# A change to a kernel

A Trainium2 kernel in Tile. Each change is traced through the code before it is run; then its result is given, and at the end why.

## The inputs

From the reference program:

~~~python
kernel_name = 'mk_perceiver_d1_seqx_r2_348fa1'
~~~

The reference program's inputs, by name, type and shape:

~~~text
x: float32 [32, 32, 512]
ctx_768: float32 [32, 257, 384]
L0_xattn_ln1_g: float32 [512]
L0_xattn_ln1_b: float32 [512]
L0_xattn_ln2_g: float32 [384]
L0_xattn_ln2_b: float32 [384]
L0_xattn_Wq: float32 [512, 512]
L0_xattn_bq: float32 [512]
L0_xattn_Wk: float32 [384, 512]
L0_xattn_bk: float32 [512]
L0_xattn_Wv: float32 [384, 512]
L0_xattn_bv: float32 [512]
L0_xattn_Wo: float32 [512, 512]
L0_xattn_bo: float32 [512]
L0_attn_Wq: float32 [512, 512]
L0_attn_bq: float32 [512]
L0_attn_Wk: float32 [512, 512]
L0_attn_bk: float32 [512]
L0_attn_Wv: float32 [512, 512]
L0_attn_bv: float32 [512]
L0_attn_Wo: float32 [512, 512]
L0_attn_bo: float32 [512]
L0_ffn_gate_w: float32 [8, 512]
L0_ffn_balance_bias: float32 [8]
L0_ffn_w1: float32 [8, 1024, 512]
L0_ffn_w2: float32 [8, 512, 1024]
~~~

## The kernel

This version passes the check below.

~~~python
from contextlib import ExitStack
import concourse.bass as bass
import concourse.tile as tile
from concourse import mybir
from concourse.bass import ts
from concourse.masks import make_identity
from concourse._compat import with_exitstack
F32 = mybir.dt.float32
AF = mybir.ActivationFunctionType
ALU = mybir.AluOpType
AX = mybir.AxisListType
PSUM = bass.MemoryType.PSUM
P = 128
EPS = 1e-5
T = 32
S = 257
NK = 256
D = 512
DC = 384
KD = D // P
KC = DC // P
HD = 32
NH = D // HD
NTT = 8
NE = 8
FF = 1024
KF = FF // P
XSCALE = D ** -0.5
ASCALE = HD ** -0.5
G1, B1, G2, B2, BQ, BK, BV, NCOL = 0, 4, 8, 11, 14, 18, 22, 26
RBO, RAQ, RAK, RAV, RAO, RBB, NROW = 0, 512, 1024, 1536, 2048, 2560, 2568
CCOS, CSIN, CTRI, NCON = 0, 32, 64, 128
@with_exitstack
def tile_perceiver_layer(
    ctx: ExitStack,
    tc: tile.TileContext,
    x: bass.AP,
    ctx_768: bass.AP,
    cols: bass.AP,
    rows: bass.AP,
    consts: bass.AP,
    xWq: bass.AP,
    xWkT: bass.AP,
    xWv: bass.AP,
    xWo: bass.AP,
    aWqT: bass.AP,
    aWkT: bass.AP,
    aWvT: bass.AP,
    aWoT: bass.AP,
    gateT: bass.AP,
    w1T: bass.AP,
    w2T: bass.AP,
    out: bass.AP,
):
    nc = tc.nc
    cpool = ctx.enter_context(tc.tile_pool(name="const", bufs=1))
    xpool = ctx.enter_context(tc.tile_pool(name="xres", bufs=1))
    spool = ctx.enter_context(tc.tile_pool(name="small", bufs=4))
    ewp = ctx.enter_context(tc.tile_pool(name="experts", bufs=3))
    ps = ctx.enter_context(tc.tile_pool(name="ps", bufs=4, space=PSUM))
    x_sb = xpool.tile([P, NTT, D], F32, name="x_sb")
    for t in range(NTT):
        nc.sync.dma_start(x_sb[:, t, :], x[ts(t, P), :])
    col = cpool.tile([P, NCOL], F32, name="col")
    nc.sync.dma_start(col, cols)
    con = cpool.tile([P, NCON], F32, name="con")
    nc.sync.dma_start(con, consts)
    gw = cpool.tile([P, KD, NE], F32, name="gw")
    nc.sync.dma_start(gw, gateT.rearrange("(k p) e -> p k e", p=P))
    ident = cpool.tile([P, P], F32, name="ident")
    make_identity(nc, ident)
    mhalf = cpool.tile([P, 16], F32, name="mhalf")
    nc.gpsimd.memset(mhalf, -0.5)
    def evac_scale_bias(i, o, src, scale, bias):
        if i % 2 == 0:
            nc.scalar.activation(o, src, AF.Identity, bias=bias, scale=scale)
        else:
            nc.vector.tensor_scalar(o, src, scale, bias, ALU.mult, ALU.add)
    def evac(i, o, src):
        if i % 2 == 0:
            nc.scalar.copy(o, src)
        else:
            nc.vector.tensor_copy(o, src)
    def rstd_of(mv, n):
        ve = spool.tile([P, n], F32, tag="ve", name="ve")
        nc.vector.tensor_scalar_add(ve, mv[:, :, 1], EPS)
        rs = spool.tile([P, n], F32, tag="rs", name="rs")
        nc.gpsimd.tensor_tensor(rs, ve, mhalf[:, :n], ALU.pow)
        return rs
    def stats_of(src, mv):
        st = spool.tile([P, nc.vector.BN_STATS_DIM], F32, tag="st", name="st")
        nc.vector.bn_stats(st, src)
        nc.vector.bn_aggr(mv, st)
    def normalize(o, src):
        mv = spool.tile([P, 1, 2], F32, tag="mv1", name="mv")
        stats_of(src, mv[:, 0, :])
        rs = rstd_of(mv, 1)
        nc.vector.tensor_scalar(
            o, src, mv[:, 0, 0:1], rs, ALU.subtract, ALU.mult
        )
    def load_expert(dst, src):
        for k in range(2):
            n = src.shape[0] // 2
            nc.gpsimd.dma_start(
                dst.rearrange("p (h r) -> p h r", h=2)[:, k, :].rearrange(
                    "p (k f) -> p k f", f=src.shape[1]
                ),
                src[ts(k, n), :].rearrange("(k p) f -> p k f", p=P),
            )
    def expert_weights(e):
        w1 = ewp.tile([P, KD * FF], F32, tag="ew", name="w1")
        load_expert(w1, w1T[e])
        w2 = ewp.tile([P, KF * D], F32, tag="ew", name="w2")
        load_expert(w2, w2T[e])
        return (
            w1.rearrange("p (k f) -> p k f", f=FF),
            w2.rearrange("p (k f) -> p k f", f=D),
        )
    with ExitStack() as attn:
        wp = attn.enter_context(tc.tile_pool(name="weights", bufs=4))
        rp = attn.enter_context(tc.tile_pool(name="rows", bufs=1))
        def load_weight(src, name):
            k, n = src.shape[0] // P, src.shape[1]
            w = wp.tile([P, KD, D], F32, tag="w", name=name)
            wv = w.rearrange("p k d -> p (k d)")[:, : k * n].rearrange(
                "p (k n) -> p k n", n=n
            )
            nc.scalar.dma_start(wv, src.rearrange("(k p) n -> p k n", p=P))
            return wv
        wq = load_weight(xWq, "wq")
        wkT = load_weight(xWkT, "wkT")
        wv = load_weight(xWv, "wv")
        wo = load_weight(xWo, "wo")
        row = rp.tile([P, NROW], F32, name="row")
        nc.scalar.dma_start(row, rows.broadcast_to([P, NROW]))
        with ExitStack() as xa:
            fm = xa.enter_context(tc.tile_pool(name="fm", bufs=2))
            qp = xa.enter_context(tc.tile_pool(name="qp", bufs=1))
            cx = xa.enter_context(tc.tile_pool(name="cx", bufs=2))
            wk = xa.enter_context(tc.tile_pool(name="xwork", bufs=2))
            ps2 = xa.enter_context(tc.tile_pool(name="psx", bufs=4, space=PSUM))
            q2T = qp.tile([P, KC, NTT * P], F32, name="q2T")
            qb = qp.tile([P, NTT], F32, name="qb")
            def load_ctx(g):
                n = cx.tile([P, 4, 2, DC], F32, tag="n", name="n")
                for b in range(4):
                    nc.sync.dma_start(
                        n[:, b],
                        ctx_768[4 * g + b, 0:NK, :].rearrange(
                            "(p c) d -> p c d", c=2
                        ),
                    )
                nl = cx.tile([P, DC], F32, tag="nl", name="nl")
                for b in range(4):
                    nc.sync.dma_start(
                        nl[ts(b, T), :],
                        ctx_768[4 * g + b, NK : NK + 1, :].broadcast_to([T, DC]),
                    )
                return n, nl
            loaded = {0: load_ctx(0), 1: load_ctx(1)}
            for h in range(2):
                x1T = fm.tile([P, KD, 4 * P], F32, tag="fm", name="x1T")
                for i in range(4):
                    t = 4 * h + i
                    y = wk.tile([P, D], F32, tag="y", bufs=3, name="y")
                    normalize(y, x_sb[:, t, :])
                    y2 = wk.tile([P, D], F32, tag="y", bufs=3, name="y2")
                    normalize(y2, y)
                    pt = ps2.tile([P, KD, P], F32, tag="pt", name="pt")
                    for k in range(KD):
                        nc.tensor.transpose(pt[:, k, :], y2[:, ts(k, P)], ident)
                    for k in range(KD):
                        evac_scale_bias(
                            k,
                            x1T[:, k, ts(i, P)],
                            pt[:, k, :],
                            col[:, G1 + k : G1 + k + 1],
                            col[:, B1 + k : B1 + k + 1],
                        )
                qT = fm.tile([P, KD, 4 * P], F32, tag="fm", name="qT")
                for e in range(KD):
                    pq = ps.tile([P, D], F32, tag="ps", name="pq")
                    for k in range(KD):
                        nc.tensor.matmul(
                            pq, wq[:, k, ts(e, P)], x1T[:, k, :],
                            start=(k == 0), stop=(k == KD - 1),
                        )
                    nc.scalar.activation(
                        qT[:, e, :], pq, AF.Identity,
                        bias=col[:, BQ + e : BQ + e + 1],
                    )
                for c in range(KC):
                    pq = ps.tile([P, D], F32, tag="ps", name="pq2")
                    for e in range(KD):
                        nc.tensor.matmul(
                            pq, wkT[:, e, ts(c, P)], qT[:, e, :],
                            start=(e == 0), stop=(e == KD - 1),
                        )
                    evac(c, q2T[:, c, ts(h, 4 * P)], pq)
                pb = ps.tile([P, D], F32, tag="ps", name="pb")
                for i in range(4):
                    for e in range(KD):
                        nc.tensor.matmul(
                            pb[:, i : i + 1],
                            qT[:, e, ts(i, P)],
                            col[:, BK + e : BK + e + 1],
                            start=(e == 0), stop=(e == KD - 1),
                        )
                nc.vector.tensor_copy(qb[:, ts(h, 4)], pb[:, 0:4])
            aq = load_weight(aWqT, "aq")
            ak = load_weight(aWkT, "ak")
            experts = {0: expert_weights(0)}
            for h in range(2):
                cT = fm.tile([P, KD, 4 * P], F32, tag="fm", name="cT")
                for i in range(4):
                    g = 4 * h + i
                    n, nl = loaded.pop(g)
                    mv = spool.tile([P, 9, 2], F32, tag="mv9", name="mv9")
                    for r in range(8):
                        stats_of(n[:, r // 2, r % 2, :], mv[:, r, :])
                    stats_of(nl, mv[:, 8, :])
                    rs = rstd_of(mv, 9)
                    for r in range(9):
                        v = n[:, r // 2, r % 2, :] if r < 8 else nl
                        nc.vector.tensor_scalar(
                            v, v, mv[:, r, 0:1], rs[:, r : r + 1],
                            ALU.subtract, ALU.mult,
                        )
                    x2T = cx.tile([P, KC, 4, S], F32, tag="x2T", name="x2T")
                    for c in range(KC):
                        sc = col[:, G2 + c : G2 + c + 1]
                        bi = col[:, B2 + c : B2 + c + 1]
                        for bp in range(2):
                            pt = ps2.tile([P, 2, 2, P], F32, tag="pt", name="pt")
                            for j in range(4):
                                nc.tensor.transpose(
                                    pt[:, j // 2, j % 2, :],
                                    n[:, 2 * bp + j // 2, j % 2, ts(c, P)],
                                    ident,
                                )
                            evac_scale_bias(
                                c + bp,
                                x2T[:, c, 2 * bp : 2 * bp + 2, 0:NK],
                                pt.rearrange("p b c k -> p b (c k)"),
                                sc, bi,
                            )
                    pt = ps2.tile([P, 4, P], F32, tag="pt", name="ptl")
                    for c in range(KC):
                        nc.tensor.transpose(pt[:, c, :], nl[:, ts(c, P)], ident)
                    for c in range(KC):
                        nc.vector.tensor_scalar(
                            x2T[:, c, :, NK : NK + 1],
                            pt[:, c, :].rearrange("p (b q) -> p b q", q=T)[:, :, 0:1],
                            col[:, G2 + c : G2 + c + 1],
                            col[:, B2 + c : B2 + c + 1],
                            ALU.mult, ALU.add,
                        )
                    pscore = ps.tile([P, D], F32, tag="ps", name="pscore")
                    for c in range(KC):
                        for b in range(4):
                            nc.tensor.matmul(
                                pscore[ts(b, T), 0:S],
                                q2T[:, c, g * P + b * T : g * P + (b + 1) * T],
                                x2T[:, c, b, :],
                                start=(c == 0), stop=(c == KC - 1),
                            )
                    sc = wk.tile([P, S], F32, tag="sc", name="sc")
                    nc.vector.tensor_scalar_add(sc, pscore[:, 0:S], qb[:, g : g + 1])
                    mx = spool.tile([P, 1], F32, tag="mx", name="mx")
                    nc.vector.reduce_max(mx, sc, axis=AX.X)
                    nm = spool.tile([P, 1], F32, tag="nm", name="nm")
                    nc.vector.tensor_scalar_mul(nm, mx, -XSCALE)
                    ex = wk.tile([P, S], F32, tag="ex", name="ex")
                    sm = spool.tile([P, 1], F32, tag="sm", name="sm")
                    nc.scalar.activation(
                        ex, sc, AF.Exp, bias=nm, scale=XSCALE, accum_out=sm
                    )
                    rc = spool.tile([P, 1], F32, tag="rc", name="rc")
                    nc.vector.reciprocal(rc, sm)
                    el = spool.tile([P, 1], F32, tag="el", name="el")
                    nc.vector.tensor_mul(el, ex[:, NK : NK + 1], rc)
                    pt = ps2.tile([P, 4, P], F32, tag="pt", name="pte")
                    for c in range(2):
                        nc.tensor.transpose(pt[:, c, :], ex[:, ts(c, P)], ident)
                    eT = wk.tile([P, 2, P], F32, tag="eT", name="eT")
                    nc.scalar.copy(eT, pt[:, 0:2, :])
                    pc = ps.tile([P, D], F32, tag="ps", name="pc")
                    for c in range(2):
                        for b in range(4):
                            nc.tensor.matmul(
                                pc[ts(b, T), 0:DC],
                                eT[:, c, ts(b, T)],
                                n[:, b, c, :],
                                start=(c == 0), stop=(c == 1),
                            )
                    cm = wk.tile([P, DC], F32, tag="y", bufs=3, name="cm")
                    nc.scalar.activation(cm, pc[:, 0:DC], AF.Copy, scale=rc)
                    cr = wk.tile([P, DC], F32, tag="y", bufs=3, name="cr")
                    nc.vector.scalar_tensor_tensor(
                        cr, nl, el, cm, op0=ALU.mult, op1=ALU.add
                    )
                    if g + 2 < NTT:
                        loaded[g + 2] = load_ctx(g + 2)
                    pt = ps2.tile([P, 4, P], F32, tag="pt", name="ptc")
                    for c in range(KC):
                        nc.tensor.transpose(pt[:, c, :], cr[:, ts(c, P)], ident)
                    for c in range(KC):
                        evac_scale_bias(
                            c,
                            cT[:, c, ts(i, P)],
                            pt[:, c, :],
                            col[:, G2 + c : G2 + c + 1],
                            col[:, B2 + c : B2 + c + 1],
                        )
                vT = fm.tile([P, KD, 4 * P], F32, tag="fm", name="vT")
                for e in range(KD):
                    pv = ps.tile([P, D], F32, tag="ps", name="pv")
                    for c in range(KC):
                        nc.tensor.matmul(
                            pv, wv[:, c, ts(e, P)], cT[:, c, :],
                            start=(c == 0), stop=(c == KC - 1),
                        )
                    nc.scalar.activation(
                        vT[:, e, :], pv, AF.Identity,
                        bias=col[:, BV + e : BV + e + 1],
                    )
                for i in range(4):
                    t = 4 * h + i
                    po = ps.tile([P, D], F32, tag="ps", name="po")
                    for e in range(KD):
                        nc.tensor.matmul(
                            po, vT[:, e, ts(i, P)], wo[:, e, :],
                            start=(e == 0), stop=(e == KD - 1),
                        )
                    ob = wk.tile([P, D], F32, tag="y", bufs=3, name="ob")
                    nc.vector.tensor_add(ob, po, row[:, RBO : RBO + D])
                    nc.vector.tensor_add(x_sb[:, t, :], x_sb[:, t, :], ob)
        av = load_weight(aWvT, "av")
        ao = load_weight(aWoT, "ao")
        with ExitStack() as sa:
            wk = sa.enter_context(tc.tile_pool(name="swork", bufs=2))
            psq = sa.enter_context(tc.tile_pool(name="psq", bufs=1, space=PSUM))
            for t in range(NTT):
                y = wk.tile([P, D], F32, tag="y", name="sy")
                normalize(y, x_sb[:, t, :])
                pt = ps.tile([P, KD, P], F32, tag="ps", name="spt")
                for k in range(KD):
                    nc.tensor.transpose(pt[:, k, :], y[:, ts(k, P)], ident)
                yT = wk.tile([P, KD, P], F32, tag="yT", name="yT")
                nc.scalar.copy(yT, pt)
                qk = wk.tile([P, 2, D], F32, tag="qk", name="qk")
                for j, (w, r) in enumerate(((aq, RAQ), (ak, RAK))):
                    pp = ps.tile([P, D], F32, tag="ps", name="pp")
                    for k in range(KD):
                        nc.tensor.matmul(
                            pp, yT[:, k, :], w[:, k, :],
                            start=(k == 0), stop=(k == KD - 1),
                        )
                    nc.vector.tensor_add(qk[:, j, :], pp, row[:, r : r + D])
                v = wk.tile([P, D], F32, tag="v", name="v")
                pp = ps.tile([P, D], F32, tag="ps", name="ppv")
                for k in range(KD):
                    nc.tensor.matmul(
                        pp, yT[:, k, :], av[:, k, :],
                        start=(k == 0), stop=(k == KD - 1),
                    )
                nc.vector.tensor_add(v, pp, row[:, RAV : RAV + D])
                qk3 = qk.rearrange("p j (h d) -> p (j h) d", d=HD)
                r1 = wk.tile([P, 2 * NH, HD], F32, tag="r1", name="r1")
                r2 = wk.tile([P, 2 * NH, HD], F32, tag="r2", name="r2")
                hh = HD // 2
                def per_head(c, n):
                    return con[:, c : c + n].unsqueeze(1).to_broadcast([P, 2 * NH, n])
                nc.gpsimd.tensor_tensor(r1, qk3, per_head(CCOS, HD), ALU.mult)
                nc.vector.tensor_tensor(
                    r2[:, :, 0:hh], qk3[:, :, hh:HD], per_head(CSIN, hh), ALU.mult
                )
                nc.vector.tensor_tensor(
                    r2[:, :, hh:HD], qk3[:, :, 0:hh], per_head(CSIN + hh, hh), ALU.mult
                )
                nc.vector.tensor_tensor(r1, r1, r2, ALU.add)
                r1f = r1.rearrange("p h d -> p (h d)")
                qkT = wk.tile([P, 2 * KD, P], F32, tag="qkT", name="qkT")
                for j in range(2):
                    pt = ps.tile([P, KD, P], F32, tag="ps", name="spt2")
                    for k in range(KD):
                        nc.tensor.transpose(
                            pt[:, k, :], r1f[:, ts(KD * j + k, P)], ident
                        )
                    nc.scalar.copy(qkT[:, ts(j, KD), :], pt)
                pq = psq.tile([P, 4, KD, P], F32, tag="pq", name="pqs")
                for k in range(KD):
                    for b in range(4):
                        for m in range(4):
                            nc.tensor.matmul(
                                pq[ts(b, T), m, 0, ts(k, T)],
                                qkT[ts(m, HD), k, ts(b, T)],
                                qkT[ts(m, HD), KD + k, ts(b, T)],
                                start=True, stop=True,
                            )
                sv = pq[:, :, 0, :].rearrange("p m (k s) -> p m k s", s=T)
                mx = spool.tile([P, 4, KD], F32, tag="smx", name="smx")
                nc.vector.tensor_reduce(mx, sv, AX.X, ALU.max)
                ex = wk.tile([P, NH, T], F32, tag="sex", name="sex")
                nc.vector.tensor_tensor(
                    ex.rearrange("p (m k) s -> p m k s", k=KD),
                    sv,
                    mx.unsqueeze(3).to_broadcast([P, 4, KD, T]),
                    ALU.subtract,
                )
                nc.scalar.activation(ex, ex, AF.Exp, scale=ASCALE)
                sm = spool.tile([P, NH], F32, tag="ssm", name="ssm")
                nc.vector.reduce_sum(sm, ex, axis=AX.X)
                rc = spool.tile([P, NH], F32, tag="src", name="src")
                nc.vector.reciprocal(rc, sm)
                at = wk.tile([P, NH, T], F32, tag="at", name="at")
                nc.vector.tensor_tensor(
                    at, ex, rc.unsqueeze(2).to_broadcast([P, NH, T]), ALU.mult
                )
                aT = wk.tile([P, NH, T], F32, tag="aT", name="aT")
                nc.vector.transpose(
                    aT.rearrange("p h q -> p (h q)"), at.rearrange("p h s -> p (h s)")
                )
                po = psq.tile([P, 4, KD, P], F32, tag="pq", name="pos")
                for k in range(KD):
                    for m in range(4):
                        for b in range(4):
                            hd = 4 * k + m
                            nc.tensor.matmul(
                                po[ts(m, HD), b, 0, ts(k, T)],
                                v[ts(b, T), ts(hd, HD)],
                                aT[ts(b, T), KD * m + k, :],
                                start=True, stop=True,
                            )
                oT = wk.tile([P, KD, 4, T], F32, tag="oT", name="oT")
                nc.vector.tensor_copy(
                    oT.rearrange("p k b q -> p b k q"),
                    po[:, :, 0, :].rearrange("p b (k q) -> p b k q", q=T),
                )
                pp = ps.tile([P, D], F32, tag="ps", name="ppo")
                for k in range(KD):
                    nc.tensor.matmul(
                        pp, oT[:, k].rearrange("p b q -> p (b q)"), ao[:, k, :],
                        start=(k == 0), stop=(k == KD - 1),
                    )
                ob = wk.tile([P, D], F32, tag="sob", name="sob")
                nc.vector.tensor_add(ob, pp, row[:, RAO : RAO + D])
                nc.vector.tensor_add(x_sb[:, t, :], x_sb[:, t, :], ob)
        bb = cpool.tile([P, NE], F32, name="bb")
        nc.vector.tensor_copy(bb, row[:, RBB : RBB + NE])
    fp = ctx.enter_context(tc.tile_pool(name="ffn", bufs=1))
    hp = ctx.enter_context(tc.tile_pool(name="hid", bufs=2))
    fw = ctx.enter_context(tc.tile_pool(name="fwork", bufs=3))
    psf = ctx.enter_context(tc.tile_pool(name="psf", bufs=4, space=PSUM))
    xT = fp.tile([P, KD, NTT * P], F32, name="xT")
    comb = fp.tile([P, NTT, NE], F32, name="comb")
    for h in range(2):
        for i in range(4):
            t = 4 * h + i
            y = fw.tile([P, D], F32, tag="y", name="fy")
            normalize(y, x_sb[:, t, :])
            pt = ps.tile([P, KD, P], F32, tag="ps", name="fpt")
            for k in range(KD):
                nc.tensor.transpose(pt[:, k, :], y[:, ts(k, P)], ident)
            evac(i, xT[:, :, ts(t, P)], pt)
        pg = psf.tile([P, D], F32, tag="psf", name="pg")
        for i in range(4):
            for k in range(KD):
                nc.tensor.matmul(
                    pg[:, ts(i, NE)], xT[:, k, ts(4 * h + i, P)], gw[:, k, :],
                    start=(k == 0), stop=(k == KD - 1),
                )
        lg = spool.tile([P, 4, NE], F32, tag="lg", name="lg")
        nc.vector.tensor_tensor(
            lg,
            pg[:, 0 : 4 * NE].rearrange("p (i e) -> p i e", e=NE),
            bb.unsqueeze(1).to_broadcast([P, 4, NE]),
            ALU.add,
        )
        gs = spool.tile([P, 4, NE], F32, tag="gs", name="gs")
        nc.scalar.activation(gs, lg, AF.Sigmoid)
        full = [P, 4, NE, NE]
        other = gs.unsqueeze(2).to_broadcast(full)
        own = gs.unsqueeze(3).to_broadcast(full)
        tri = (
            con[:, CTRI : CTRI + NE * NE]
            .rearrange("p (e f) -> p e f", f=NE)
            .unsqueeze(1)
            .to_broadcast(full)
        )
        gt = fw.tile(full, F32, tag="gt", name="gt")
        nc.vector.tensor_tensor(gt, other, own, ALU.is_gt)
        eq = fw.tile(full, F32, tag="eq", name="eq")
        nc.vector.tensor_tensor(eq, other, own, ALU.is_equal)
        nc.vector.tensor_tensor(eq, eq, tri, ALU.mult)
        nc.vector.tensor_tensor(gt, gt, eq, ALU.add)
        rank = spool.tile([P, 4, NE], F32, tag="rank", name="rank")
        nc.vector.tensor_reduce(rank, gt, AX.X, ALU.add)
        sel = spool.tile([P, 4, NE], F32, tag="sel", name="sel")
        nc.vector.scalar_tensor_tensor(
            sel, rank, 1.5, gs, op0=ALU.is_lt, op1=ALU.mult
        )
        den = spool.tile([P, 4], F32, tag="den", name="den")
        nc.vector.reduce_sum(den, sel, axis=AX.X)
        nc.vector.tensor_scalar_add(den, den, 1e-6)
        rden = spool.tile([P, 4], F32, tag="rden", name="rden")
        nc.vector.reciprocal(rden, den)
        nc.vector.tensor_tensor(
            comb[:, ts(h, 4), :], sel, rden.unsqueeze(2).to_broadcast([P, 4, NE]),
            ALU.mult,
        )
    for e in range(NE):
        w1, w2 = experts.pop(e)
        if e + 1 < NE:
            experts[e + 1] = expert_weights(e + 1)
        for h in range(2):
            hT = hp.tile([P, KF, 4 * P], F32, tag="hT", name="hT")
            for f in range(KF):
                ph = ps.tile([P, D], F32, tag="ps", name="ph")
                for k in range(KD):
                    nc.tensor.matmul(
                        ph, w1[:, k, ts(f, P)], xT[:, k, ts(h, 4 * P)],
                        start=(k == 0), stop=(k == KD - 1),
                    )
                sg = fw.tile([P, D], F32, tag="sg", name="sg")
                nc.scalar.activation(sg, ph, AF.Sigmoid)
                nc.vector.tensor_mul(hT[:, f, :], ph, sg)
            for i in range(4):
                t = 4 * h + i
                po = psf.tile([P, D], F32, tag="psf", name="fpo")
                for f in range(KF):
                    nc.tensor.matmul(
                        po, hT[:, f, ts(i, P)], w2[:, f, :],
                        start=(f == 0), stop=(f == KF - 1),
                    )
                nc.vector.scalar_tensor_tensor(
                    x_sb[:, t, :], po, comb[:, t, e : e + 1], x_sb[:, t, :],
                    op0=ALU.mult, op1=ALU.add,
                )
                if e == NE - 1:
                    nc.sync.dma_start(out[ts(t, P), :], x_sb[:, t, :])
def kernel(**inputs):
    import numpy as np
    import concourse.bacc as bacc
    from concourse.bass_utils import run_bass_kernel_spmd
    a = {k: np.asarray(v) for k, v in inputs.items()}
    def feat(name):
        return a[name].reshape(-1, P).T
    half = HD // 2
    theta = np.float32(10000.0) ** (-np.arange(half, dtype=np.float32) / half)
    freq = np.arange(T, dtype=np.float32)[:, None] * theta[None, :]
    cos, sin = np.cos(freq), np.sin(freq)
    rope = np.concatenate([cos, cos, -sin, sin], axis=1)
    tri = np.tril(np.ones((NE, NE)), -1).reshape(1, NE * NE)
    consts = np.concatenate(
        [np.tile(rope, (P // T, 1)), np.tile(tri, (P, 1))], axis=1
    )
    named = {
        "x": a["x"].reshape(NTT * P, D),
        "ctx_768": a["ctx_768"],
        "cols": np.concatenate(
            [feat("L0_xattn_" + n) for n in ("ln1_g", "ln1_b", "ln2_g", "ln2_b", "bq", "bk", "bv")],
            axis=1,
        ),
        "rows": np.concatenate(
            [a[n] for n in ("L0_xattn_bo", "L0_attn_bq", "L0_attn_bk", "L0_attn_bv", "L0_attn_bo", "L0_ffn_balance_bias")]
        ).reshape(1, NROW),
        "consts": consts.astype(np.float32),
        "xWq": a["L0_xattn_Wq"],
        "xWkT": a["L0_xattn_Wk"].T,
        "xWv": a["L0_xattn_Wv"],
        "xWo": a["L0_xattn_Wo"],
        "aWqT": a["L0_attn_Wq"].T,
        "aWkT": a["L0_attn_Wk"].T,
        "aWvT": a["L0_attn_Wv"].T,
        "aWoT": a["L0_attn_Wo"].T,
        "gateT": a["L0_ffn_gate_w"].T,
        "w1T": a["L0_ffn_w1"].transpose(0, 2, 1),
        "w2T": a["L0_ffn_w2"].transpose(0, 2, 1),
    }
    nc = bacc.Bacc("TRN2", target_bir_lowering=False, num_devices=1)
    arrays, args = {}, {}
    for name, v in named.items():
        v = np.ascontiguousarray(v)
        arrays[f"in_{name}_dram"] = v
        args[name] = nc.dram_tensor(
            f"in_{name}_dram", v.shape, mybir.dt.from_np(v.dtype), kind="ExternalInput"
        ).ap()
    args["out"] = nc.dram_tensor(
        "out_0_dram", (NTT * P, D), F32, kind="ExternalOutput"
    ).ap()
    with tile.TileContext(nc) as tc:
        tile_perceiver_layer(tc, **args)
    r = run_bass_kernel_spmd(nc, [arrays], core_ids=[0])
    return r.results[0]["out_0_dram"].reshape(a["x"].shape)
~~~

## The check

Each version is built for the chip and then run in the instruction-level simulator with its race detector on. The run must end, and the outputs must be finite and agree with the reference within bounds. A version can fail by a data race, a semaphore race, a deadlock, NaN or inf, wrong values, a read of memory that it has not written, or a refusal by the build. The simulator fills memory that was never written with NaN and refuses most reads of bytes that still belong to an earlier tile. Tile gives a tile its slot at its first write; tiles of one tag take their slots in the order in which the code first writes them, while other ready work may be reordered; a deadlock over slots is found when the kernel is built.

## Change 1, to the kernel above

~~~diff
--- before.py
+++ after.py
@@ -6,6 +6,8 @@
 from concourse.masks import make_identity
 from concourse._compat import with_exitstack
 F32 = mybir.dt.float32
+I32 = mybir.dt.int32
+U32 = mybir.dt.uint32
 AF = mybir.ActivationFunctionType
 ALU = mybir.AluOpType
 AX = mybir.AxisListType
@@ -25,6 +27,9 @@
 NE = 8
 FF = 1024
 KF = FF // P
+LIST = NTT * P
+CAP = 384
+YI, YC, YW = D, D + 4, D + 16
 XSCALE = D ** -0.5
 ASCALE = HD ** -0.5
 G1, B1, G2, B2, BQ, BK, BV, NCOL = 0, 4, 8, 11, 14, 18, 22, 26
@@ -448,97 +453,202 @@
                 nc.vector.tensor_add(x_sb[:, t, :], x_sb[:, t, :], ob)
         bb = cpool.tile([P, NE], F32, name="bb")
         nc.vector.tensor_copy(bb, row[:, RBB : RBB + NE])
-    fp = ctx.enter_context(tc.tile_pool(name="ffn", bufs=1))
+    rt = ctx.enter_context(tc.tile_pool(name="route", bufs=2))
+    keep = ctx.enter_context(tc.tile_pool(name="keep", bufs=1))
+    fw = ctx.enter_context(tc.tile_pool(name="fwork", bufs=2))
     hp = ctx.enter_context(tc.tile_pool(name="hid", bufs=2))
-    fw = ctx.enter_context(tc.tile_pool(name="fwork", bufs=3))
     psf = ctx.enter_context(tc.tile_pool(name="psf", bufs=4, space=PSUM))
-    xT = fp.tile([P, KD, NTT * P], F32, name="xT")
-    comb = fp.tile([P, NTT, NE], F32, name="comb")
-    for h in range(2):
-        for i in range(4):
-            t = 4 * h + i
-            y = fw.tile([P, D], F32, tag="y", name="fy")
-            normalize(y, x_sb[:, t, :])
-            pt = ps.tile([P, KD, P], F32, tag="ps", name="fpt")
+    dp = ctx.enter_context(tc.tile_pool(name="lists", bufs=1, space=bass.MemoryType.DRAM))
+    xs_d = dp.tile([NE * LIST, YW], F32, name="xs_d")
+    iof = keep.tile([P, NE], F32, name="iof")
+    nc.gpsimd.iota(
+        iof, pattern=[[1, NE]], base=0, channel_multiplier=0,
+        allow_small_or_imprecise_dtypes=True,
+    )
+    ebase = keep.tile([P, NE], F32, name="ebase")
+    nc.gpsimd.iota(
+        ebase, pattern=[[LIST, NE]], base=0, channel_multiplier=0,
+        allow_small_or_imprecise_dtypes=True,
+    )
+    slot = keep.tile([P, LIST // P], F32, name="slot")
+    nc.gpsimd.iota(
+        slot, pattern=[[P, LIST // P]], base=0, channel_multiplier=1,
+        allow_small_or_imprecise_dtypes=True,
+    )
+    tok = keep.tile([P, NTT], I32, name="tok")
+    nc.gpsimd.iota(tok, pattern=[[P, NTT]], base=0, channel_multiplier=1)
+    ones = keep.tile([P, P], F32, name="ones")
+    nc.gpsimd.memset(ones, 1.0)
+    before = keep.tile([P, P], F32, name="before")
+    nc.gpsimd.affine_select(
+        out=before, in_=ones, pattern=[[1, P]], base=0, channel_multiplier=-1,
+        compare_op=ALU.is_gt, fill=0.0,
+    )
+    for t in range(NTT):
+        nc.sync.dma_start(out[ts(t, P), :], x_sb[:, t, :])
+    scatters = []
+    cum = None
+    for t in range(NTT):
+        y = rt.tile([P, YW], F32, tag="fy", bufs=4, name="fy")
+        normalize(y[:, 0:D], x_sb[:, t, :])
+        pt = ps.tile([P, KD, P], F32, tag="ps", name="fpt")
+        for k in range(KD):
+            nc.tensor.transpose(pt[:, k, :], y[:, ts(k, P)], ident)
+        yT = rt.tile([P, KD, P], F32, tag="fyT", name="fyT")
+        evac(t, yT, pt)
+        pg = psf.tile([P, D], F32, tag="psf", name="pg")
+        for k in range(KD):
+            nc.tensor.matmul(
+                pg[:, 0:NE], yT[:, k, :], gw[:, k, :],
+                start=(k == 0), stop=(k == KD - 1),
+            )
+        lg = rt.tile([P, NE], F32, tag="lg", name="lg")
+        nc.vector.tensor_add(lg, pg[:, 0:NE], bb)
+        top = rt.tile([P, 8], F32, tag="top", name="top")
+        nc.vector.max(top, lg)
+        best = rt.tile([P, 8], U32, tag="best", name="best")
+        nc.vector.max_index(best, top, lg)
+        m = rt.tile([P, 2, NE], F32, tag="m", name="m")
+        nc.vector.tensor_tensor(
+            m,
+            iof.unsqueeze(1).to_broadcast([P, 2, NE]),
+            best[:, 0:2].unsqueeze(2).to_broadcast([P, 2, NE]),
+            ALU.is_equal,
+        )
+        mk = rt.tile([P, NE], F32, tag="mk", name="mk")
+        nc.vector.tensor_add(mk, m[:, 0, :], m[:, 1, :])
+        pr = psf.tile([P, D], F32, tag="psf", name="pr")
+        nc.tensor.matmul(pr[:, 0:NE], before, mk, start=True, stop=(cum is None))
+        if cum is not None:
+            nc.tensor.matmul(pr[:, 0:NE], ones, cum, start=False, stop=True)
+            nxt = keep.tile([P, NE], F32, name=f"cum{t}")
+            nc.gpsimd.tensor_tensor(nxt, cum, mk, ALU.add)
+            cum = nxt
+        else:
+            cum = keep.tile([P, NE], F32, name="cum0")
+            nc.gpsimd.tensor_copy(cum, mk)
+        dst = rt.tile([P, NE], F32, tag="dst", name="dst")
+        nc.vector.tensor_add(dst, pr[:, 0:NE], ebase)
+        dm = rt.tile([P, 2, NE], F32, tag="dm", name="dm")
+        nc.vector.tensor_tensor(
+            dm, m, dst.unsqueeze(1).to_broadcast([P, 2, NE]), ALU.mult
+        )
+        place = rt.tile([P, 2], F32, tag="place", name="place")
+        nc.vector.tensor_reduce(place, dm, AX.X, ALU.add)
+        pi = rt.tile([P, 2], I32, tag="pi", bufs=4, name="pi")
+        nc.vector.tensor_copy(pi, place)
+        en = rt.tile([P, 2], F32, tag="en", name="en")
+        nc.scalar.activation(en, top[:, 0:2], AF.Exp, scale=-1.0)
+        nc.vector.tensor_scalar_add(en, en, 1.0)
+        sg = rt.tile([P, 2], F32, tag="sg2", name="sg2")
+        nc.vector.reciprocal(sg, en)
+        den = rt.tile([P, 1], F32, tag="den", name="den")
+        nc.vector.reduce_sum(den, sg, axis=AX.X)
+        nc.vector.tensor_scalar_add(den, den, 1e-6)
+        rden = rt.tile([P, 1], F32, tag="rden", name="rden")
+        nc.vector.reciprocal(rden, den)
+        c2 = rt.tile([P, 2], F32, tag="c2", name="c2")
+        nc.vector.tensor_scalar_mul(c2, sg, rden)
+        cb = rt.tile([P, NE], F32, tag="cb", name="cb")
+        nc.vector.tensor_scalar_mul(cb, m[:, 0, :], c2[:, 0:1])
+        nc.vector.scalar_tensor_tensor(
+            y[:, YC : YC + NE], m[:, 1, :], c2[:, 1:2], cb, op0=ALU.mult, op1=ALU.add
+        )
+        nc.gpsimd.tensor_copy(y[:, YI : YI + 1].bitcast(I32), tok[:, t : t + 1])
+        nc.gpsimd.memset(y[:, YI + 1 : YC], 0.0)
+        for j in range(2):
+            s = nc.gpsimd.indirect_dma_start(
+                out=xs_d[:, :],
+                out_offset=bass.IndirectOffsetOnAxis(ap=pi[:, j : j + 1], axis=0),
+                in_=y,
+                in_offset=None,
+                bounds_check=NE * LIST - 1,
+                oob_is_err=False,
+            )
+            for p in scatters:
+                tc.declare_no_dep(s.ins, p.ins, reason="rows of their own")
+            scatters.append(s)
+    pn = psf.tile([P, D], F32, tag="psf", name="pn")
+    nc.tensor.matmul(pn[:, 0:NE], ones, cum, start=True, stop=True)
+    cnt = keep.tile([P, NE], F32, name="cnt")
+    nc.vector.tensor_copy(cnt, pn[:, 0:NE])
+    most = keep.tile([P, 1], F32, name="most")
+    nc.vector.reduce_max(most, cnt, axis=AX.X)
+    mosti = keep.tile([P, 1], I32, name="mosti")
+    nc.vector.tensor_copy(mosti, most)
+    full = [P, NE, LIST // P]
+    taken = keep.tile(full, I32, name="taken")
+    nc.vector.tensor_tensor(
+        taken,
+        slot.unsqueeze(1).to_broadcast(full),
+        cnt.unsqueeze(2).to_broadcast(full),
+        ALU.is_lt,
+    )
+    idx = keep.tile(full, I32, name="idx")
+    nc.gpsimd.iota(
+        idx, pattern=[[0, NE], [0, LIST // P]], base=NTT * P, channel_multiplier=1
+    )
+    def expert_rows(e, w1, w2, c0, nb):
+        n = nb * P
+        xs = fw.tile([P, CAP // P, YW], F32, tag="xs", name="xs")
+        r0 = e * LIST + c0 * P
+        nc.sync.dma_start(
+            xs[:, 0:nb, :],
+            xs_d[r0 : r0 + n, :].rearrange("(c p) w -> p c w", p=P),
+        )
+        nc.vector.copy_predicated(
+            idx[:, e, c0 : c0 + nb],
+            taken[:, e, c0 : c0 + nb],
+            xs[:, 0:nb, YI : YI + 1].rearrange("p c o -> p (c o)").bitcast(I32),
+        )
+        xT = fw.tile([P, KD, CAP], F32, tag="xT", name="xT")
+        for c in range(nb):
+            pt = ps.tile([P, KD, P], F32, tag="ps", name="xpt")
             for k in range(KD):
-                nc.tensor.transpose(pt[:, k, :], y[:, ts(k, P)], ident)
-            evac(i, xT[:, :, ts(t, P)], pt)
-        pg = psf.tile([P, D], F32, tag="psf", name="pg")
-        for i in range(4):
+                nc.tensor.transpose(pt[:, k, :], xs[:, c, ts(k, P)], ident)
+            evac(c, xT[:, :, ts(c, P)], pt)
+        hT = hp.tile([P, KF, CAP], F32, tag="hT", name="hT")
+        for f in range(KF):
+            ph = ps.tile([P, D], F32, tag="ps", name="ph")
             for k in range(KD):
                 nc.tensor.matmul(
-                    pg[:, ts(i, NE)], xT[:, k, ts(4 * h + i, P)], gw[:, k, :],
+                    ph[:, 0:n], w1[:, k, ts(f, P)], xT[:, k, 0:n],
                     start=(k == 0), stop=(k == KD - 1),
                 )
-        lg = spool.tile([P, 4, NE], F32, tag="lg", name="lg")
-        nc.vector.tensor_tensor(
-            lg,
-            pg[:, 0 : 4 * NE].rearrange("p (i e) -> p i e", e=NE),
-            bb.unsqueeze(1).to_broadcast([P, 4, NE]),
-            ALU.add,
-        )
-        gs = spool.tile([P, 4, NE], F32, tag="gs", name="gs")
-        nc.scalar.activation(gs, lg, AF.Sigmoid)
-        full = [P, 4, NE, NE]
-        other = gs.unsqueeze(2).to_broadcast(full)
-        own = gs.unsqueeze(3).to_broadcast(full)
-        tri = (
-            con[:, CTRI : CTRI + NE * NE]
-            .rearrange("p (e f) -> p e f", f=NE)
-            .unsqueeze(1)
-            .to_broadcast(full)
-        )
-        gt = fw.tile(full, F32, tag="gt", name="gt")
-        nc.vector.tensor_tensor(gt, other, own, ALU.is_gt)
-        eq = fw.tile(full, F32, tag="eq", name="eq")
-        nc.vector.tensor_tensor(eq, other, own, ALU.is_equal)
-        nc.vector.tensor_tensor(eq, eq, tri, ALU.mult)
-        nc.vector.tensor_tensor(gt, gt, eq, ALU.add)
-        rank = spool.tile([P, 4, NE], F32, tag="rank", name="rank")
-        nc.vector.tensor_reduce(rank, gt, AX.X, ALU.add)
-        sel = spool.tile([P, 4, NE], F32, tag="sel", name="sel")
-        nc.vector.scalar_tensor_tensor(
-            sel, rank, 1.5, gs, op0=ALU.is_lt, op1=ALU.mult
-        )
-        den = spool.tile([P, 4], F32, tag="den", name="den")
-        nc.vector.reduce_sum(den, sel, axis=AX.X)
-        nc.vector.tensor_scalar_add(den, den, 1e-6)
-        rden = spool.tile([P, 4], F32, tag="rden", name="rden")
-        nc.vector.reciprocal(rden, den)
-        nc.vector.tensor_tensor(
-            comb[:, ts(h, 4), :], sel, rden.unsqueeze(2).to_broadcast([P, 4, NE]),
-            ALU.mult,
-        )
+            sg = fw.tile([P, CAP], F32, tag="sg", bufs=3, name="sg")
+            nc.scalar.activation(sg[:, 0:n], ph[:, 0:n], AF.Sigmoid)
+            nc.vector.tensor_mul(hT[:, f, 0:n], ph[:, 0:n], sg[:, 0:n])
+        for c in range(nb):
+            po = psf.tile([P, D], F32, tag="psf", name="fpo")
+            for f in range(KF):
+                nc.tensor.matmul(
+                    po, hT[:, f, ts(c, P)], w2[:, f, :],
+                    start=(f == 0), stop=(f == KF - 1),
+                )
+            ob = fw.tile([P, D], F32, tag="fob", bufs=3, name="fob")
+            nc.vector.tensor_scalar_mul(ob, po, xs[:, c, YC + e : YC + e + 1])
+            nc.gpsimd.indirect_dma_start(
+                out=out,
+                out_offset=bass.IndirectOffsetOnAxis(
+                    ap=idx[:, e, c0 + c : c0 + c + 1], axis=0
+                ),
+                in_=ob,
+                in_offset=None,
+                bounds_check=NTT * P + P - 1,
+                oob_is_err=True,
+                compute_op=ALU.add,
+            )
+    nmax = nc.values_load(mosti[0:1, 0:1], min_val=0, max_val=NTT * P)
+    for c0 in range(CAP // P, LIST // P, CAP // P):
+        with tc.If(nmax > c0 * P):
+            for e in range(NE):
+                w1, w2 = expert_weights(e)
+                expert_rows(e, w1, w2, c0, min(CAP // P, LIST // P - c0))
     for e in range(NE):
         w1, w2 = experts.pop(e)
         if e + 1 < NE:
             experts[e + 1] = expert_weights(e + 1)
-        for h in range(2):
-            hT = hp.tile([P, KF, 4 * P], F32, tag="hT", name="hT")
-            for f in range(KF):
-                ph = ps.tile([P, D], F32, tag="ps", name="ph")
-                for k in range(KD):
-                    nc.tensor.matmul(
-                        ph, w1[:, k, ts(f, P)], xT[:, k, ts(h, 4 * P)],
-                        start=(k == 0), stop=(k == KD - 1),
-                    )
-                sg = fw.tile([P, D], F32, tag="sg", name="sg")
-                nc.scalar.activation(sg, ph, AF.Sigmoid)
-                nc.vector.tensor_mul(hT[:, f, :], ph, sg)
-            for i in range(4):
-                t = 4 * h + i
-                po = psf.tile([P, D], F32, tag="psf", name="fpo")
-                for f in range(KF):
-                    nc.tensor.matmul(
-                        po, hT[:, f, ts(i, P)], w2[:, f, :],
-                        start=(f == 0), stop=(f == KF - 1),
-                    )
-                nc.vector.scalar_tensor_tensor(
-                    x_sb[:, t, :], po, comb[:, t, e : e + 1], x_sb[:, t, :],
-                    op0=ALU.mult, op1=ALU.add,
-                )
-                if e == NE - 1:
-                    nc.sync.dma_start(out[ts(t, P), :], x_sb[:, t, :])
+        expert_rows(e, w1, w2, 0, CAP // P)
 def kernel(**inputs):
     import numpy as np
     import concourse.bacc as bacc
@@ -587,9 +697,9 @@
             f"in_{name}_dram", v.shape, mybir.dt.from_np(v.dtype), kind="ExternalInput"
         ).ap()
     args["out"] = nc.dram_tensor(
-        "out_0_dram", (NTT * P, D), F32, kind="ExternalOutput"
+        "out_0_dram", (NTT * P + P, D), F32, kind="ExternalOutput"
     ).ap()
     with tile.TileContext(nc) as tc:
         tile_perceiver_layer(tc, **args)
     r = run_bass_kernel_spmd(nc, [arrays], core_ids=[0])
-    return r.results[0]["out_0_dram"].reshape(a["x"].shape)
+    return r.results[0]["out_0_dram"][: NTT * P].reshape(a["x"].shape)
~~~

### Trace

1. Inventory of the diff.
 - Constants: `I32`, `U32`, `LIST` = 1024, `CAP` = 384, `YI` = 512, `YC` = 516, `YW` = 528.
 - Pools: `ffn` goes; `route`, `keep` and a DRAM pool `lists` come, with `xs_d` [8192, 528]; `fwork` goes to bufs=2, and `hid` and `psf` stay.
 - Constant tiles: `iof`, `ebase`, `slot`, `tok`, `ones`, `before`.
 - `out` rows 0..1023 are stored from `x_sb` before the FFN.
 - Routing loop: 8 trips, tags `fy`, `fyT`, `psf`, `m`, `pi` and others; 16 scatters to `xs_d` with `declare_no_dep`.
 - Counts: `cnt`, `mosti`, `taken`, `idx`.
 - `expert_rows`: load, predicated copy, matmuls, accumulating scatter to `out`.
 - Two `tc.If` blocks (c0 = 3, 6), each with eight `expert_weights(e)` calls on tag `ew`.
 - The main expert loop now calls `expert_rows(e, w1, w2, 0, 3)`.
 - `out` grows to 1152 rows; the host slices the first 1024.

2. Space. PSUM holds `ps` 4 banks plus `psf` 4 banks = 8, and `psx` and `psq` are closed by then. SBUF per partition: `x_sb` 16 KiB, `experts` 48 KiB, `fy` 4 × 2112 B, `fyT` 4 KiB, `xs` 2 × 6336 B, `xT` 2 × 6144 B, `sg` 4.5 KiB, `fob` 6 KiB, `hT` 2 × 12288 B. That is near 130 KiB with the small tiles, far below about 208 KiB.

3. Rank arithmetic. `before` keeps `ones` where j − p > 0, so as lhsT it gives output row j the sum of `mk` over p < j. Trip t=0: `cum is None`, one matmul with start and stop both true. Trip t=1: a second matmul adds `ones`ᵀ·`cum0`, the count of tile 0, and `nxt` is built afterwards. Trip t=7 ends with `cum7` over all tiles. Adding `ebase` gives e·1024 + rank, exact in fp32 and at most 8191. The two choices of a token land in different experts, so all 2048 rows are distinct.

4. Row contents. `y[:, 0:512]` is written by `normalize`, column 512 by the `tok` copy, 513..515 by the memset, 516..523 by `scalar_tensor_tensor`. Is 524..527 written? 528 is `YW`, and `YC + NE` = 524, so `y[:, 524:528]` has no writer. `in_=y` in the scatter sends all 528 columns. That is a read of unwritten SBUF bytes: a fault candidate in the simulator on any schedule, though no arithmetic uses those columns later.

5. PSUM and engines. `pr`, `pg` and `pn` are read by VectorE only, into SBUF. The GpSimd operations (`tensor_tensor` on `cum` and `mk`, the copy of `tok`) touch SBUF only. The accumulating DMA is issued from `nc.gpsimd`, and the Trainium skill's page on DMA ties accumulation to that path. These operands look legal.

6. Padding rows of `xs_d`. The expert lists hold 2048 rows altogether. The main loop reads 8 × 384 = 3072 rows, so at least 1024 were never written. Do they reach a result? `taken` is 0 for them, so `idx` stays 1024 + p and their `ob` rows go to dump rows that the host drops. The values that the load into `xs` reads are still NaN, and the weight column `YC + e` as well. The dump rows of `out` are also never initialised before the accumulate. No line zero-fills either one. This is a second fault met at run time, certain whatever the routing.

7. Duplicate destinations in one accumulating scatter. The skill warns that a repeated index keeps only one addend. Real tokens occur once per expert and padding uses 1024 + p, one per partition, so indices are unique within a DMA.

8. Scatter ordering. `declare_no_dep` drops edges between writers of disjoint rows, as step 3 shows. Whether the later `xs_d` loads wait on all 16 scatters or on the last alone depends on the tracker, which is not printed; that stays open and carries no weight.

9. Slots of tag `ew`. `ewp` has `bufs=3`, and each tile is 4096 fp32 = 16 KiB. Before the context loop, `experts = {0: expert_weights(0)}` writes w1(0) into slot 0 and w2(0) into slot 1. Slot 2 is free. Who reads w1(0) and w2(0)? Only `experts.pop(e)` with e = 0, followed by `expert_rows(e, w1, w2, 0, CAP // P)`, in the last loop.

10. The first `tc.If` stands before that loop. Its trip e=0 calls `expert_weights(0)` anew: w1' takes slot 2. Then `w2 = ewp.tile(... tag="ew")` is written by `load_expert(w2, w2T[e])`, and it needs a fourth slot. Could a slot free up?
 - w1(0) in slot 0: its last reader is in the final loop, after both If blocks.
 - w2(0) in slot 1: likewise.
 - w1' in slot 2: its readers are the `ph` matmuls of `expert_rows` inside the same If. Could these run first and release it? They need only `w1`, `xT` and PSUM. With slot 2 released after the last `ph` matmul, w2' could enter slot 2 and feed the `po` matmuls.

11. Step 10 listed only w2(0) and w1(0) as obstacles, so the w1' path needs following. `hT` has one buffer of [P, 8, 384] for the whole trip and does not depend on w2', so all 32 `ph` matmuls can issue without w2'. Slot 2 then goes w1'(0) → w2'(0) → w1'(1) → w2'(1), and so on through trip 7. One rotating slot suffices as long as the scheduler may place the w1' reads ahead of the w2' load, though the code writes that load first. Reordering of other ready work is permitted, and tag order is kept. After the Ifs, trip 0 of the main loop uses slots 0 and 1 while w1(1) takes slot 2. So a slot deadlock is not forced by the count.

12. Does the If change that? Its contents are scheduled as a unit, but reordering within the unit is still available. The w2' load waits for a release inside the same block. The load is on the GpSimd queue; the `ph` matmuls need `xs` from the sync queue, and the GpSimd scatters of `ob` come after. No cycle appears.

13. Does the If body run? `nmax > 384` requires an expert with over 384 of 1024 tokens, against a mean of 256. Either way it is built.

14. Weighing. Nothing printed closes the unwritten bytes. First met is step 4: the first scatter reads `y[:, 524:528]`, never written, at t=0. Then step 6: list rows never written are read by the load. Both are certain on every schedule. A simulator that lets DMA copy such bytes would instead object at the first compute on NaN, which makes E the near alternative. A build deadlock over `ew` remains possible, with a single rotating slot inside the If. The forecast is a read of memory never written.

Verdict before the run: it reads memory that it has not written, or goes out of bounds (chance of passing: 6 in 100).

### Result

The version deadlocked.

~~~text
DeadlockException: Deadlock detected!
Tile w1_4068 (needed by I-4067, BassTileConditionalBlock from kernel.py::643) is waiting for a slot of tag 'ew' of pool 'experts' (bufs=3); only 2 of that tag's slots are held (by w1_505, w2_508), but this control-flow block can't start until as many are free as its body uses.
If the tiles on a line above must be live at the same time, raise bufs= for their tag or give some of them another tag.
  line 702, in kernel: with tile.TileContext(nc) as tc:
~~~

## Trying a fix

The message says that a conditional block, needing `w1_4068`, waits for tag `ew` of pool `experts` (bufs=3): `w1_505` and `w2_508` hold 2 slots, so one is free. The block cannot start until as many are free as its body uses. Its body writes 16 such tiles, two per `expert_weights(e)` for eight experts, so it likely claims all three. The holders are the pair from `experts = {0: expert_weights(0)}`, whose readers stand in the last loop, behind both `tc.If` blocks. Steps 10 to 12 let one slot rotate inside the block and overlook this entry condition. The new `with tc.If(nmax > c0 * P):`, placed before `experts.pop(e)`, set the fault off. A repair must let the held pair be read before either block. Moving both blocks behind the main loop does that and keeps the prefetch and `bufs=3`.

~~~diff
--- before.py
+++ after.py
@@ -639,4 +639,9 @@
                 compute_op=ALU.add,
             )
+    for e in range(NE):
+        w1, w2 = experts.pop(e)
+        if e + 1 < NE:
+            experts[e + 1] = expert_weights(e + 1)
+        expert_rows(e, w1, w2, 0, CAP // P)
     nmax = nc.values_load(mosti[0:1, 0:1], min_val=0, max_val=NTT * P)
     for c0 in range(CAP // P, LIST // P, CAP // P):
@@ -645,9 +650,4 @@
                 w1, w2 = expert_weights(e)
                 expert_rows(e, w1, w2, c0, min(CAP // P, LIST // P - c0))
-    for e in range(NE):
-        w1, w2 = experts.pop(e)
-        if e + 1 < NE:
-            experts[e + 1] = expert_weights(e + 1)
-        expert_rows(e, w1, w2, 0, CAP // P)
 def kernel(**inputs):
     import numpy as np
~~~

After the main loop every `ew` tile has had its last reader, so all three slots can be free when each block starts. The main loop needs at most three at once: a pair in use and the next `w1`. Sums into `out` only change order, and no space is added. The risk is what the deadlock hid: the unwritten columns `y[:, 524:528]` of step 4 and the unwritten list rows of step 6, either of which may stop the run. Chance of passing: 42 in 100.

The patched version read memory that it had not written, or went out of bounds.

~~~text
RuntimeError: Attempt to read data for sbuf tensor fy_3498 (id: 480) accessed memory that's potentially conflicting with
  - aq_501 (line 129, id: 107)
~~~

### A second try, on top of the first

The build's deadlock is gone, and the fault it hid now shows. The message says that a read of `fy_3498` meets bytes that may still belong to `aq_501`. Tile `y` is 528 columns wide; its writers cover 0 to 511, 512, 513 to 515 and 516 to 523. Columns 524 to 527 are never claimed, yet the scatter sends all of `in_=y`, as step 4 found. `YW` set to `D + 16` sets it off; `D + 12` ends the row at its last written column. The same slip stands in DRAM, as step 6 found: 2048 rows of `xs_d` are written, 3072 are read by the main loop. Rows 1024 to 1151 of `out` are also accumulated into unwritten. A zero fill before the scatters serves both.

~~~diff
--- before.py
+++ after.py
@@ -30,5 +30,5 @@
 LIST = NTT * P
 CAP = 384
-YI, YC, YW = D, D + 4, D + 16
+YI, YC, YW = D, D + 4, D + 12
 XSCALE = D ** -0.5
 ASCALE = HD ** -0.5
@@ -487,4 +487,11 @@
     for t in range(NTT):
         nc.sync.dma_start(out[ts(t, P), :], x_sb[:, t, :])
+    zero = keep.tile([P, YW], F32, name="zero")
+    nc.gpsimd.memset(zero, 0.0)
+    nc.sync.dma_start(
+        xs_d[:, :].rearrange("(c p) w -> p c w", p=P),
+        zero.unsqueeze(1).to_broadcast([P, NE * LIST // P, YW]),
+    )
+    nc.sync.dma_start(out[ts(NTT, P), :], zero[:, 0:D])
     scatters = []
     cum = None
~~~

With 524 columns every byte of `y` sent has a writer, every list row holds zeros or a token, and padding adds zero to initialised dump rows. The fill covers 64 blocks of 128 rows from one tile of 2096 bytes per partition; it gives about 512 data descriptors per engine, far under 65,535. `declare_no_dep` names only scatter pairs, so each scatter should still wait for the fill. The open risk is the ordering of step 8 and any race around the indirect accumulates into `out`. Chance of passing: 60 in 100.

The patched version passed the check.

The patched version passed, though it was not run on a chip. The runs confirm the entry condition and, with the narrower row, the end of the refused read. The fills of `xs_d` and of the extra `out` rows came in one patch, so neither is proven needed by these runs. The patch cures the deadlock. The blocks can no longer precede the main loop, and the scatters wait for the fill. "A repair must let the held pair be read before either block" is too strong: by the message's rule, a pool of their own for the blocks' weights or dropping the preload could also leave the slots free at entry. "likely claims all three" was a guess; the exact count is not printed.

## Why change 1 failed

For a tag whose held tiles its body does not use, as `ew` here, a control-flow block starts only when as many slots of the tag are free as its body uses. The rule comes from the scheduler's own message. Before the change there was no `tc.If`, and expert 0's pair was popped first, so its slots came free in turn.

The second fault has its own rule: a tile owns only the bytes that were written to it, and a DMA that sends the whole tile reads the rest from whatever lay there before. No arithmetic needs to use those columns.

On a chip. The build stops while the instructions are being ordered, so no program exists and nothing reaches a chip.

The trace in hindsight. Step 12 went wrong at "The w2' load waits for a release inside the same block" and "No cycle appears": the wait is at the block's entry, for a release outside it. Step 11's conclusion that "a slot deadlock is not forced by the count" is false too. Steps 10 and 11 had the right count of held and free slots, but "One rotating slot suffices" assumed that a block takes slots one at a time as its body runs.

Step 14 then ranked two run-time faults above a build-time one, which comes first. Step 11's "one buffer" for `hT` holds only as one tile per trip, since `hp` has `bufs=2`. Step 2's listed items sum to about 135 KiB, which changes nothing.

Step 4 was borne out once the build went through. Step 6's unwritten rows were filled in the same patch, so how they alone would have failed was not run, and step 14's "certain" for them is untested.

To carry over. When a change puts tile writes inside a `tc.If`, count the slots of each tag that are still held by tiles written before the block whose last reader stands inside it or after it. For a tag whose held tiles the body does not use, as `ew` here, the rest must cover the body's need at entry. Reuse inside the block is possible, as 16 tiles on three slots in the patched version show, but it does not let the block start with fewer free slots than that need. A build-time fault hides run-time ones, so keep those on the list after it is mended.
